# A change to a kernel

A Trainium2 kernel in Tile. Each change is traced through the code before it is run; then its result is given, and at the end why.

## The inputs

The reference program's inputs, by name, type and shape:

~~~text
x: float32 [64, 256, 256]
ctx_1024: float32 [64, 120, 256]
g_xattn: float32 [2]
g_ffn: float32 [2]
L0_xattn_Wq: float32 [1024, 256]
L0_xattn_Wk: float32 [1024, 256]
L0_xattn_Wv: float32 [1024, 256]
L0_xattn_Wo: float32 [256, 1024]
L0_xattn_bo: float32 [256]
L0_ffn_gate_w: float32 [256, 8]
L0_ffn_gate_b: float32 [8]
L0_ffn_expert_w: float32 [8, 256, 256]
L0_ffn_expert_b: float32 [8, 256]
L1_xattn_wq: float32 [256, 256]
L1_xattn_bq: float32 [256]
L1_xattn_wk: float32 [256, 256]
L1_xattn_bk: float32 [256]
L1_xattn_wv: float32 [256, 256]
L1_xattn_bv: float32 [256]
L1_xattn_wo: float32 [256, 256]
L1_xattn_bo: float32 [256]
L1_ffn_router_indices: int32 [512, 2]
L1_ffn_routing_weights: float32 [512, 8]
L1_ffn_gate_up_proj: float32 [8, 256, 512]
L1_ffn_gate_up_proj_bias: float32 [8, 512]
L1_ffn_down_proj: float32 [8, 256, 256]
L1_ffn_down_proj_bias: float32 [8, 256]
~~~

## The kernel

This version passes the check below.

~~~python
from contextlib import ExitStack
import concourse.bass as bass
import concourse.tile as tile
from concourse import mybir
from concourse.masks import make_identity
from concourse._compat import with_exitstack
F32 = mybir.dt.float32
I32 = mybir.dt.int32
AF = mybir.ActivationFunctionType
ALU = mybir.AluOpType
AX = mybir.AxisListType
P = 128
D = 256
NQ = 256
NK = 120
NB = 2
NT = NB * NQ // P
TOK = NB * NQ
CTX = NB * NK
H0, D0 = 16, 64
H1, D1 = 16, 16
NC0 = H0 * D0 // P
NE = 8
VW = 2 * D1
EPS = 1e-5
THRESHOLD = 0.1
ALPHA = 1.702
LIMIT = 7.0
@with_exitstack
def kernel_body(
    ctx: ExitStack,
    tc: tile.TileContext,
    x,
    ctxT,
    g,
    wqT0,
    wkT0,
    wvT0,
    woT0,
    bo0,
    gate_w,
    gate_b,
    expert_w,
    expert_b,
    wq1,
    bq1,
    wk1,
    bk1,
    wv1,
    bv1,
    wo1,
    bo1,
    ridx,
    rw,
    gu_w,
    gu_b,
    dn_w,
    dn_b,
    out,
    n_groups,
):
    nc = tc.nc
    PSUM = bass.MemoryType.PSUM
    const = ctx.enter_context(tc.tile_pool(name="const", bufs=1))
    wp = ctx.enter_context(tc.tile_pool(name="weights", bufs=1))
    xp = ctx.enter_context(tc.tile_pool(name="x", bufs=3))
    cp = ctx.enter_context(tc.tile_pool(name="ctx", bufs=3))
    lnp = ctx.enter_context(tc.tile_pool(name="ln", bufs=2))
    xnp = ctx.enter_context(tc.tile_pool(name="xn", bufs=1))
    t4 = ctx.enter_context(tc.tile_pool(name="t4", bufs=4))
    qp = ctx.enter_context(tc.tile_pool(name="q", bufs=2))
    kp = ctx.enter_context(tc.tile_pool(name="k", bufs=2))
    vp = ctx.enter_context(tc.tile_pool(name="v", bufs=2))
    exp_f = ctx.enter_context(tc.tile_pool(name="exp_f", bufs=4))
    exp_b = ctx.enter_context(tc.tile_pool(name="exp_b", bufs=4))
    atp = ctx.enter_context(tc.tile_pool(name="attnT", bufs=6))
    aop = ctx.enter_context(tc.tile_pool(name="ao", bufs=1))
    bdp = ctx.enter_context(tc.tile_pool(name="bd", bufs=2))
    sm = ctx.enter_context(tc.tile_pool(name="small", bufs=4))
    ps_s = ctx.enter_context(tc.tile_pool(name="ps_s", bufs=2, space=PSUM))
    ps_m = ctx.enter_context(tc.tile_pool(name="ps_m", bufs=4, space=PSUM))
    def mm_psum():
        return ps_m.tile([P, 512], F32, tag="mm", name="mm")
    def t_psum():
        return ps_m.tile([P, 512], F32, tag="mm", name="tp")
    xv = x.rearrange("(b p c) d -> p b (c d)", p=P, c=NQ // P)
    ov = out.rearrange("(b p c) d -> p b (c d)", p=P, c=NQ // P)
    ctxv = ctxT.rearrange("(k p) n -> p k n", p=P)
    def load_group(gi):
        xt = xp.tile([P, NT, D], F32, tag="x", name="xt")
        nc.sync.dma_start(
            out=xt.rearrange("p (b c) d -> p b (c d)", b=NB),
            in_=xv[:, gi * NB : (gi + 1) * NB, :],
        )
        ct = cp.tile([P, 2, CTX], F32, tag="ct", name="ct")
        nc.sync.dma_start(out=ct, in_=ctxv[:, :, gi * CTX : (gi + 1) * CTX])
        return xt, ct
    first = load_group(0)
    def weight(ap, name, k):
        n = ap.shape[-1]
        t = wp.tile([P, k, n], F32, tag=name, name=name)
        nc.sync.dma_start(out=t, in_=ap.rearrange("(k p) n -> p k n", p=P))
        return t
    def rows(ap, name):
        n = ap.shape[-1]
        t = const.tile([P, n], F32, tag=name, name=name)
        nc.sync.dma_start(out=t, in_=ap.partition_broadcast(P))
        return t
    def plain(ap, name, dtype=F32):
        t = const.tile(list(ap.shape), dtype, tag=name, name=name)
        nc.sync.dma_start(out=t, in_=ap)
        return t
    ident = const.tile([P, P], F32, tag="ident", name="ident")
    make_identity(nc, ident)
    mhalf = const.tile([P, NT], F32, tag="mhalf", name="mhalf")
    nc.gpsimd.memset(mhalf, -0.5)
    wk0_s = weight(wkT0, "wk0", 2)
    wv0_s = weight(wvT0, "wv0", 2)
    wq0_s = weight(wqT0, "wq0", 2)
    g_s = rows(g, "g")
    bo0_s = rows(bo0, "bo0")
    wo0_s = weight(woT0, "wo0", NC0)
    gw_s = weight(gate_w, "gw", 2)
    gb_s = rows(gate_b, "gb")
    ew_s = wp.tile([P, 2, NE, D], F32, tag="ew", name="ew")
    for k in range(2):
        nc.sync.dma_start(
            out=ew_s[:, k], in_=expert_w[:, k * P : (k + 1) * P, :].rearrange("e p n -> p e n")
        )
    def padded(ap, name):
        t = const.tile([P, ap.shape[-1]], F32, tag=name, name=name)
        nc.gpsimd.memset(t, 0.0)
        nc.sync.dma_start(out=t[: ap.shape[0], :], in_=ap)
        return t
    eb_s = padded(expert_b, "eb")
    wT = const.tile([P, TOK], F32, tag="wT", name="wT")
    nc.gpsimd.memset(wT, 0.0)
    wq1_s = weight(wq1, "wq1", 2)
    wk1_s = weight(wk1, "wk1", 2)
    wv1_s = weight(wv1, "wv1", 2)
    wo1_s = weight(wo1, "wo1", 2)
    bq1_s = plain(bq1, "bq1")
    bk1_s = plain(bk1, "bk1")
    bv1_s = rows(bv1, "bv1")
    bo1_s = rows(bo1, "bo1")
    tg = const.tile([P, 4], F32, tag="tg", name="tg")
    nc.scalar.activation(tg, g_s, AF.Tanh)
    tg_x0, tg_x1, tg_f0, tg_f1 = (tg[:, i : i + 1] for i in range(4))
    nc.vector.tensor_scalar(bo0_s, bo0_s, tg_x0, None, ALU.mult)
    nc.vector.tensor_scalar(bo1_s, bo1_s, tg_x1, None, ALU.mult)
    hmask8 = const.tile([P, 8], F32, tag="hmask8", name="hmask8")
    nc.gpsimd.memset(hmask8, 1.0)
    nc.gpsimd.affine_select(
        out=hmask8, in_=hmask8, compare_op=ALU.is_ge, fill=0.0,
        base=0, pattern=[[-D1, 8]], channel_multiplier=1,
    )
    nc.gpsimd.affine_select(
        out=hmask8, in_=hmask8, compare_op=ALU.is_ge, fill=0.0,
        base=D1 - 1, pattern=[[D1, 8]], channel_multiplier=-1,
    )
    hmask = const.tile([P, 4], F32, tag="hmask", name="hmask")
    nc.gpsimd.tensor_tensor(hmask, hmask8[:, :4], hmask8[:, 4:], ALU.add)
    vsp = []
    for i in range(2):
        t = const.tile([NK, NB, H1 // 2, 2 * VW], F32, tag=f"vsp{i}", name=f"vsp{i}")
        nc.gpsimd.memset(t, 0.0)
        vsp.append(t)
    def layernorm_T(xt):
        st = lnp.tile([P, NT, 6], F32, tag="st", name="st")
        mv = lnp.tile([P, NT, 2], F32, tag="mv", name="mv")
        for t in range(NT):
            nc.vector.bn_stats(out=st[:, t, :], in_=xt[:, t, :])
            nc.vector.bn_aggr(out=mv[:, t, :], in_=st[:, t, :])
        rstd = lnp.tile([P, NT], F32, tag="rstd", name="rstd")
        nc.gpsimd.tensor_scalar(rstd, mv[:, :, 1], EPS, None, ALU.add)
        nc.gpsimd.tensor_tensor(rstd, rstd, mhalf, ALU.pow)
        yield 0.5
        xn = xnp.tile([P, NT, D], F32, tag="xn", name="xn")
        for t in range(NT):
            nc.vector.tensor_scalar(
                xn[:, t, :], xt[:, t, :], mv[:, t, 0:1], rstd[:, t : t + 1],
                ALU.subtract, ALU.mult,
            )
        yield 0.5
        xnT = t4.tile([P, 2, TOK], F32, tag="t4", name="xnT")
        for k in range(2):
            tp = t_psum()
            for t in range(NT):
                nc.tensor.transpose(
                    tp[:, t * P : (t + 1) * P], xn[:, t, k * P : (k + 1) * P], ident
                )
            nc.scalar.copy(xnT[:, k, :], tp)
            yield 0.5
        return xnT
    def softmax(sp, scale, pool):
        sv = sp[:, :, : 4 * NK].rearrange("p j (c n) -> p j c n", n=NK)
        mx = sm.tile([P, 2, 4], F32, tag="mx", name="mx")
        nc.vector.tensor_reduce(mx, sv, AX.X, ALU.max)
        ex = pool.tile([P, 2, 4, NK], F32, tag="ex", name="ex")
        nc.vector.tensor_tensor(
            ex, sv, mx.unsqueeze(3).to_broadcast([P, 2, 4, NK]), ALU.subtract
        )
        nc.scalar.activation(ex, ex, AF.Exp, scale=scale)
        s = sm.tile([P, 2, 4], F32, tag="sum", name="sum")
        nc.vector.tensor_reduce(s, ex, AX.X, ALU.add)
        nc.vector.reciprocal(s, s)
        nc.gpsimd.tensor_tensor(
            ex, ex, s.unsqueeze(3).to_broadcast([P, 2, 4, NK]), ALU.mult
        )
        return ex
    def transposed(exs, c):
        tp = t_psum()
        for j in range(2):
            for t in range(2):
                o = (j * 2 + t) * P
                nc.tensor.transpose(tp[:NK, o : o + P], exs[t][:, j, c, :], ident)
        aT = atp.tile([NK, 2, NQ], F32, tag="aT", name="aT")
        nc.scalar.copy(aT.rearrange("p j n -> p (j n)"), tp[:NK, :])
        return aT
    def project_out(xt, ts, aoT, w, n, gate):
        ps = mm_psum()
        for i in range(2):
            for c in range(n):
                nc.tensor.matmul(
                    ps[:, i * D : (i + 1) * D],
                    lhsT=aoT[:, c, i * P : (i + 1) * P],
                    rhs=w[:, c, :],
                    start=(c == 0),
                    stop=(c == n - 1),
                )
            if n > 2 and i == 0:
                yield 0.43 * n
        xs = xt[:, ts : ts + 2, :].rearrange("p t d -> p (t d)")
        nc.vector.scalar_tensor_tensor(xs, ps, gate, xs, ALU.mult, ALU.add)
        yield 0.43 * n
    def add_bias(xt, gated_bias):
        nc.gpsimd.tensor_tensor(
            xt, xt, gated_bias.unsqueeze(1).to_broadcast([P, NT, D]), ALU.add
        )
    def context0(ct):
        kT = kp.tile([P, NC0, CTX], F32, tag="kT", name="kT", bufs=1)
        for c2 in range(NC0 // 2):
            ps = mm_psum()
            for i in range(2):
                c = c2 * 2 + i
                for k in range(2):
                    nc.tensor.matmul(
                        ps[:, i * CTX : (i + 1) * CTX],
                        lhsT=wk0_s[:, k, c * P : (c + 1) * P],
                        rhs=ct[:, k, :],
                        start=(k == 0),
                        stop=(k == 1),
                    )
            nc.scalar.copy(
                kT[:, c2 * 2 : c2 * 2 + 2, :].rearrange("p c n -> p (c n)"), ps[:, : 2 * CTX]
            )
            yield 1.6
        vs = []
        for b in range(NB):
            v = vp.tile([NK, H0 * D0], F32, tag="v0", name="v0")
            for n in range(2):
                ps = mm_psum()
                for k in range(2):
                    nc.tensor.matmul(
                        ps[:NK, :],
                        lhsT=ct[:, k, b * NK : (b + 1) * NK],
                        rhs=wv0_s[:, k, n * 512 : (n + 1) * 512],
                        start=(k == 0),
                        stop=(k == 1),
                    )
                nc.scalar.copy(v[:, n * 512 : (n + 1) * 512], ps[:NK, :])
                yield 1.7
            vs.append(v)
        return kT, vs
    def attention0(xt, xnT, kT, vs):
        nch = NC0 // 2
        def queries(b, hf):
            qT = qp.tile([P, nch, NQ], F32, tag="qT", name="qT")
            for c2 in range(nch // 2):
                ps = mm_psum()
                for i in range(2):
                    c = hf * nch + c2 * 2 + i
                    for k in range(2):
                        nc.tensor.matmul(
                            ps[:, i * NQ : (i + 1) * NQ],
                            lhsT=wq0_s[:, k, c * P : (c + 1) * P],
                            rhs=xnT[:, k, b * NQ : (b + 1) * NQ],
                            start=(k == 0),
                            stop=(k == 1),
                        )
                nc.scalar.copy(
                    qT[:, c2 * 2 : c2 * 2 + 2, :].rearrange("p c n -> p (c n)"), ps
                )
                yield 1.7
            return qT
        def scores(b, hf, qT):
            exs = []
            for t in range(2):
                sp = ps_s.tile([P, 2, 512], F32, tag="sp", name="sp")
                for ci in range(nch):
                    for j in range(2):
                        r = slice(j * D0, (j + 1) * D0)
                        nc.tensor.matmul(
                            sp[:, j, ci * NK : (ci + 1) * NK],
                            lhsT=qT[r, ci, t * P : (t + 1) * P],
                            rhs=kT[r, hf * nch + ci, b * NK : (b + 1) * NK],
                            start=True,
                            stop=True,
                        )
                exs.append(softmax(sp, D0**-0.5, exp_f))
                yield 0.9
            return exs
        def attend(b, hf, exs, aoT):
            for c2 in range(nch // 2):
                aTs = []
                for i in range(2):
                    aTs.append(transposed(exs, c2 * 2 + i))
                    yield 0.45
                ps = mm_psum()
                for i in range(2):
                    for j in range(2):
                        h = 2 * (hf * nch + c2 * 2 + i) + j
                        nc.tensor.matmul(
                            ps[j * D0 : (j + 1) * D0, i * NQ : (i + 1) * NQ],
                            lhsT=vs[b][:, h * D0 : (h + 1) * D0],
                            rhs=aTs[i][:, j, :],
                            start=True,
                            stop=True,
                        )
                c = hf * nch + c2 * 2
                nc.scalar.copy(
                    aoT[:, c : c + 2, :], ps.rearrange("p (i n) -> p i n", i=2)
                )
                yield 1.2
        def finish(b, hf, exs):
            yield from attend(b, hf, exs, aoT[b])
            if hf == 1:
                yield from project_out(xt, b * 2, aoT[b], wo0_s, NC0, tg_x0)
        add_bias(xt, bo0_s)
        aoT = {}
        before = None
        for b in range(NB):
            aoT[b] = aop.tile([P, NC0, NQ], F32, tag="ao0", name="ao0")
            for hf in range(2):
                qT = yield from queries(b, hf)
                exs = yield from scores(b, hf, qT)
                if before is not None:
                    yield from finish(*before)
                before = (b, hf, exs)
        yield from finish(*before)
    def add_weighted_bias(xt, w, bias):
        tp = t_psum()
        for t in range(NT):
            nc.tensor.transpose(tp[:NE, t * P : (t + 1) * P], w[:, t, :], ident)
        nc.scalar.copy(wT[:NE, :], tp[:NE, :])
        yield 0.5
        for tt in range(NT // 2):
            ps = mm_psum()
            for i in range(2):
                t = tt * 2 + i
                nc.tensor.matmul(
                    ps[:, i * D : (i + 1) * D],
                    lhsT=wT[:, t * P : (t + 1) * P],
                    rhs=bias,
                    start=True,
                    stop=True,
                )
            xs = xt[:, tt * 2 : tt * 2 + 2, :].rearrange("p t d -> p (t d)")
            nc.vector.tensor_tensor(xs, ps, xs, ALU.add)
            yield 0.9
    def ffn0(xt):
        xnT = yield from layernorm_T(xt)
        ps = mm_psum()
        for t in range(NT):
            for k in range(2):
                nc.tensor.matmul(
                    ps[:, t * NE : (t + 1) * NE],
                    lhsT=xnT[:, k, t * P : (t + 1) * P],
                    rhs=gw_s[:, k, :],
                    start=(k == 0),
                    stop=(k == 1),
                )
        full = [P, NT, NE]
        w = sm.tile(full, F32, tag="w", name="w")
        s = sm.tile([P, NT], F32, tag="ws", name="ws")
        z = sm.tile([P, NT], F32, tag="wz", name="wz")
        wide = s.unsqueeze(2).to_broadcast(full)
        nc.vector.tensor_tensor(
            w, ps[:, : NT * NE].rearrange("p (t e) -> p t e", t=NT),
            gb_s.unsqueeze(1).to_broadcast(full), ALU.add,
        )
        nc.vector.tensor_reduce(s, w, AX.X, ALU.max)
        nc.vector.tensor_tensor(w, w, wide, ALU.subtract)
        nc.scalar.activation(w, w, AF.Exp)
        yield 1.8
        nc.vector.tensor_reduce(s, w, AX.X, ALU.add)
        nc.vector.reciprocal(s, s)
        nc.vector.tensor_tensor(w, w, wide, ALU.mult)
        nc.vector.scalar_tensor_tensor(w, w, THRESHOLD, w, ALU.is_ge, ALU.mult)
        nc.vector.tensor_reduce(s, w, AX.X, ALU.add)
        nc.vector.tensor_scalar(z, s, 0.0, None, ALU.is_equal)
        nc.vector.tensor_tensor(s, s, z, ALU.add)
        nc.vector.reciprocal(s, s)
        nc.vector.tensor_tensor(w, w, wide, ALU.mult)
        nc.vector.tensor_scalar(w, w, tg_f0, None, ALU.mult)
        yield 1.0
        for t in range(NT):
            for e2 in range(NE // 2):
                ps = mm_psum()
                for k in range(2):
                    nc.tensor.matmul(
                        ps,
                        lhsT=xnT[:, k, t * P : (t + 1) * P],
                        rhs=ew_s[:, k, e2 * 2 : e2 * 2 + 2, :].rearrange("p e n -> p (e n)"),
                        start=(k == 0),
                        stop=(k == 1),
                    )
                for i in range(2):
                    e = e2 * 2 + i
                    nc.vector.scalar_tensor_tensor(
                        xt[:, t, :], ps[:, i * D : (i + 1) * D], w[:, t, e : e + 1],
                        xt[:, t, :], ALU.mult, ALU.add,
                    )
                yield 1.7
            if t == 0:
                yield from add_weighted_bias(xt, w, eb_s)
    def context1(ct, v):
        ps = mm_psum()
        for m in range(2):
            for k in range(2):
                nc.tensor.matmul(
                    ps[:, m * CTX : (m + 1) * CTX],
                    lhsT=wk1_s[:, k, m * P : (m + 1) * P],
                    rhs=ct[:, k, :],
                    start=(k == 0),
                    stop=(k == 1),
                )
        kT = kp.tile([P, 2, CTX], F32, tag="kT1", name="kT1", bufs=1)
        for m in range(2):
            nc.scalar.activation(
                kT[:, m, :], ps[:, m * CTX : (m + 1) * CTX], AF.Identity,
                bias=bk1_s[:, m : m + 1],
            )
        yield 1.6
        ps = mm_psum()
        for b in range(NB):
            for k in range(2):
                nc.tensor.matmul(
                    ps[:NK, b * D : (b + 1) * D],
                    lhsT=ct[:, k, b * NK : (b + 1) * NK],
                    rhs=wv1_s[:, k, :],
                    start=(k == 0),
                    stop=(k == 1),
                )
        pv = ps[:NK, :].rearrange("p (b r i d) -> p b r i d", b=NB, i=2, d=D1)
        bv = bv1_s[:NK, :].rearrange("p (r i d) -> p r i d", i=2, d=D1)
        for i in range(2):
            for b in range(NB):
                o = i * (VW + D1)
                nc.vector.tensor_tensor(
                    v[:, b, :, o : o + D1], pv[:, b, :, i, :], bv[:, :, i, :], ALU.add
                )
        yield 1.7
        return kT
    def attention1(xt, kT, v):
        xnT = yield from layernorm_T(xt)
        qT = t4.tile([P, 2, TOK], F32, tag="t4", name="qT1")
        for m in range(2):
            ps = mm_psum()
            for k in range(2):
                nc.tensor.matmul(
                    ps,
                    lhsT=wq1_s[:, k, m * P : (m + 1) * P],
                    rhs=xnT[:, k, :],
                    start=(k == 0),
                    stop=(k == 1),
                )
            nc.scalar.activation(qT[:, m, :], ps, AF.Identity, bias=bq1_s[:, m : m + 1])
            yield 1.7
        aoT = t4.tile([P, 2, TOK], F32, tag="t4", name="ao1")
        add_bias(xt, bo1_s)
        def scores(b, m):
            kbd = bdp.tile([P, 4, NK], F32, tag="kbd", name="kbd")
            nc.gpsimd.tensor_tensor(
                kbd,
                kT[:, m, b * NK : (b + 1) * NK].unsqueeze(1).to_broadcast([P, 4, NK]),
                hmask.unsqueeze(2).to_broadcast([P, 4, NK]),
                ALU.mult,
            )
            exs = []
            for t in range(2):
                o = b * NQ + t * P
                sp = ps_s.tile([P, 2, 512], F32, tag="sp", name="sp")
                for j in range(2):
                    r = slice(j * 64, (j + 1) * 64)
                    nc.tensor.matmul(
                        sp[:, j, : 4 * NK],
                        lhsT=qT[r, m, o : o + P],
                        rhs=kbd[r].rearrange("p h n -> p (h n)"),
                        start=True,
                        stop=True,
                    )
                exs.append(softmax(sp, D1**-0.5, exp_b))
                yield 0.8
            return exs
        def attend(b, m, exs):
            aTs = []
            for c in range(4):
                aTs.append(transposed(exs, c))
                yield 0.45
            ps = mm_psum()
            for c in (0, 2, 1, 3):
                for j in range(2):
                    r, i = j * 2 + c // 2, c % 2
                    nc.tensor.matmul(
                        ps[r * VW : (r + 1) * VW, :NQ],
                        lhsT=v[:, b, m * 4 + r, i * VW : (i + 1) * VW],
                        rhs=aTs[c][:, j, :],
                        start=(i == 0),
                        stop=(i == 1),
                    )
            nc.scalar.copy(aoT[:, m, b * NQ : (b + 1) * NQ], ps[:, :NQ])
            yield 1.2
        def finish(b, m, exs):
            yield from attend(b, m, exs)
            if m == 1:
                yield from project_out(
                    xt, b * 2, aoT[:, :, b * NQ : (b + 1) * NQ], wo1_s, 2, tg_x1
                )
        before = None
        for b in range(NB):
            for m in range(2):
                exs = yield from scores(b, m)
                if before is not None:
                    yield from finish(*before)
                before = (b, m, exs)
        yield from finish(*before)
    def ffn1(xt):
        shape = [P, NT, NE]
        idx = sm.tile([P, NT, 2], I32, tag="idx", name="idx", bufs=1)
        rws = sm.tile(shape, F32, tag="rws", name="rws", bufs=1)
        for b in range(NB):
            tb = slice(b * NQ, (b + 1) * NQ)
            nc.sync.dma_start(
                out=idx[:, b * 2 : b * 2 + 2, :], in_=ridx[tb, :].rearrange("(p c) k -> p c k", p=P)
            )
            nc.sync.dma_start(
                out=rws[:, b * 2 : b * 2 + 2, :], in_=rw[tb, :].rearrange("(p c) e -> p c e", p=P)
            )
        gub_s = plain(gu_b, "gub")
        dnb_s = padded(dn_b, "dnb")
        lane_i = sm.tile([P, NE], I32, tag="lane_i", name="lane_i", bufs=1)
        nc.gpsimd.iota(lane_i, pattern=[[1, NE]], base=0, channel_multiplier=0)
        lane = sm.tile([P, NE], F32, tag="lane", name="lane", bufs=1)
        nc.vector.tensor_copy(lane, lane_i)
        idxf = sm.tile([P, NT, 2], F32, tag="idxf", name="idxf", bufs=1)
        nc.vector.tensor_copy(idxf, idx)
        w = sm.tile(shape, F32, tag="w1", name="w1", bufs=1)
        hit = sm.tile(shape, F32, tag="hit", name="hit", bufs=1)
        for k, o in enumerate((w, hit)):
            nc.vector.tensor_tensor(
                o, lane.unsqueeze(1).to_broadcast(shape),
                idxf[:, :, k : k + 1].to_broadcast(shape), ALU.is_equal,
            )
        nc.vector.tensor_tensor(w, w, hit, ALU.add)
        nc.vector.tensor_tensor(w, w, rws, ALU.mult)
        nc.vector.tensor_scalar(w, w, tg_f1, None, ALU.mult)
        xnT = yield from layernorm_T(xt)
        yield from add_weighted_bias(xt, w, dnb_s)
        for e in range(NE):
            gu = exp_b.tile([P, 2, 2, D], F32, tag="ex", name="gu")
            nc.sync.dma_start(out=gu, in_=gu_w[e].rearrange("(k p) s n -> p k s n", p=P))
            dn = cp.tile([P, 2, D], F32, tag="ct", name="dn")
            nc.sync.dma_start(out=dn, in_=dn_w[e].rearrange("(k p) n -> p k n", p=P))
            hT = t4.tile([P, 2, TOK], F32, tag="t4", name="hT")
            for m in range(2):
                pss = []
                for s in range(2):
                    ps = mm_psum()
                    for k in range(2):
                        nc.tensor.matmul(
                            ps,
                            lhsT=gu[:, k, s, m * P : (m + 1) * P],
                            rhs=xnT[:, k, :],
                            start=(k == 0),
                            stop=(k == 1),
                        )
                    pss.append(ps)
                gate = atp.tile([P, TOK], F32, tag="aT", name="gate")
                up = atp.tile([P, TOK], F32, tag="aT", name="up")
                sig = atp.tile([P, TOK], F32, tag="aT", name="sig")
                nc.vector.tensor_scalar(
                    gate, pss[0], gub_s[:, e, 0, m : m + 1], LIMIT, ALU.add, ALU.min
                )
                nc.vector.tensor_scalar(
                    up, pss[1], gub_s[:, e, 1, m : m + 1], LIMIT, ALU.add, ALU.min
                )
                nc.vector.tensor_scalar(up, up, -LIMIT, 1.0, ALU.max, ALU.add)
                nc.scalar.activation(sig, gate, AF.Sigmoid, scale=ALPHA)
                nc.vector.tensor_tensor(gate, gate, sig, ALU.mult)
                nc.vector.tensor_tensor(hT[:, m, :], up, gate, ALU.mult)
                yield 3.4
            for tt in range(NT // 2):
                ps = mm_psum()
                for i in range(2):
                    t = tt * 2 + i
                    for m in range(2):
                        nc.tensor.matmul(
                            ps[:, i * D : (i + 1) * D],
                            lhsT=hT[:, m, t * P : (t + 1) * P],
                            rhs=dn[:, m, :],
                            start=(m == 0),
                            stop=(m == 1),
                        )
                for i in range(2):
                    t = tt * 2 + i
                    nc.vector.scalar_tensor_tensor(
                        xt[:, t, :], ps[:, i * D : (i + 1) * D], w[:, t, e : e + 1],
                        xt[:, t, :], ALU.mult, ALU.add,
                    )
                yield 1.7
    def front(xt, ct):
        xnT = yield from layernorm_T(xt)
        kT, vs = yield from context0(ct)
        yield from attention0(xt, xnT, kT, vs)
    def back(gi, xt, ct):
        kT = yield from context1(ct, vsp[gi % 2])
        yield from ffn0(xt)
        yield from attention1(xt, kT, vsp[gi % 2])
        if gi == 0:
            yield from ffn1(xt)
        nc.sync.dma_start(
            out=ov[:, gi * NB : (gi + 1) * NB, :],
            in_=xt.rearrange("p (b c) d -> p b (c d)", b=NB),
        )
    def together(*stages):
        live = [[0.0, i, g, total] for i, (g, total) in enumerate(stages)]
        while live:
            s = min(live)
            try:
                s[0] += next(s[2]) / s[3]
            except StopIteration:
                live.remove(s)
    FRONT, BACK, FIRST = 66.0, 63.0, 105.0
    loaded = {0: first}
    for gi in range(n_groups + 1):
        stages = []
        if gi + 1 < n_groups:
            loaded[gi + 1] = load_group(gi + 1)
        if gi > 0:
            stages.append((back(gi - 1, *loaded.pop(gi - 1)), FIRST if gi == 1 else BACK))
        if gi < n_groups:
            stages.append((front(*loaded[gi]), FRONT))
        together(*stages)
def _laid_out(i):
    import numpy as np
    c = np.ascontiguousarray
    a = {k: np.asarray(v) for k, v in i.items()}
    def columns(v):
        return c(v.reshape(-1, P).T)
    gu = a["L1_ffn_gate_up_proj"]
    gub = a["L1_ffn_gate_up_proj_bias"]
    return {
        "x": c(a["x"].reshape(-1, D)),
        "ctxT": c(a["ctx_1024"].reshape(-1, D).T),
        "g": np.concatenate([a["g_xattn"], a["g_ffn"]]),
        "wqT0": c(a["L0_xattn_Wq"].T),
        "wkT0": c(a["L0_xattn_Wk"].T),
        "wvT0": c(a["L0_xattn_Wv"].T),
        "woT0": c(a["L0_xattn_Wo"].T),
        "bo0": c(a["L0_xattn_bo"]),
        "gate_w": c(a["L0_ffn_gate_w"]),
        "gate_b": c(a["L0_ffn_gate_b"]),
        "expert_w": c(a["L0_ffn_expert_w"]),
        "expert_b": c(a["L0_ffn_expert_b"]),
        "wq1": c(a["L1_xattn_wq"]),
        "bq1": columns(a["L1_xattn_bq"]),
        "wk1": c(a["L1_xattn_wk"]),
        "bk1": columns(a["L1_xattn_bk"]),
        "wv1": c(a["L1_xattn_wv"]),
        "bv1": c(a["L1_xattn_bv"]),
        "wo1": c(a["L1_xattn_wo"]),
        "bo1": c(a["L1_xattn_bo"]),
        "ridx": c(a["L1_ffn_router_indices"]),
        "rw": c(a["L1_ffn_routing_weights"]),
        "gu_w": c(gu.reshape(NE, D, D, 2).transpose(0, 1, 3, 2)),
        "gu_b": c(gub.reshape(NE, 2, P, 2).transpose(2, 0, 3, 1)),
        "dn_w": c(a["L1_ffn_down_proj"]),
        "dn_b": c(a["L1_ffn_down_proj_bias"]),
    }
def _program(arrays, n_tokens, n_groups):
    import concourse.bacc as bacc
    nc = bacc.Bacc("TRN2", target_bir_lowering=False, num_devices=1)
    args = [
        nc.dram_tensor(f"in_{k}", v.shape, mybir.dt.from_np(v.dtype), kind="ExternalInput").ap()
        for k, v in arrays.items()
    ]
    args.append(nc.dram_tensor("out_x", (n_tokens, D), F32, kind="ExternalOutput").ap())
    with tile.TileContext(nc) as tc:
        kernel_body(tc, *args, n_groups=n_groups)
    return nc
def kernel(**inputs):
    from concourse.bass_utils import run_bass_kernel_spmd
    arrays = _laid_out(inputs)
    n = arrays["x"].shape[0]
    nc = _program(arrays, n, n // TOK)
    r = run_bass_kernel_spmd(nc, [{f"in_{k}": v for k, v in arrays.items()}], core_ids=[0])
    return r.results[0]["out_x"].reshape(n // NQ, NQ, D)
~~~

## The check

Each version is built for the chip and then run in the instruction-level simulator with its race detector on. The run must end, and the outputs must be finite and agree with the reference within bounds. A version can fail by a data race, a semaphore race, a deadlock, NaN or inf, wrong values, a read of memory that it has not written, or a refusal by the build. The simulator fills memory that was never written with NaN and refuses most reads of bytes that still belong to an earlier tile. Tile gives a tile its slot at its first write; tiles of one tag take their slots in the order in which the code first writes them, while other ready work may be reordered; a deadlock over slots is found when the kernel is built. The race detector takes semaphore waits and drains, with what follows from them, as order. Queue order serves between TensorE's matmuls and transposes, except in the row-tile case below; on another engine it does not order a compute instruction's write after an earlier compute instruction's read, whatever the distance. It also counts as data races, when nothing orders them, two engines on one PSUM bank and 32-partition quadrant, reads included; two matmuls from different row tiles of one tiling mode into one bank and quadrant; and two Pool instructions in which different Q7 cores both read or both write the same 16 partitions, the cores being counted from each operand's start partition. A wait on an engine's compute instruction covers its earlier compute instructions. Most reads of SBUF or PSUM bytes last written under another tensor's name are refused, padding included.

## Change 1, to the kernel above

~~~diff
--- before.py
+++ after.py
@@ -22,6 +22,7 @@
 NC0 = H0 * D0 // P
 NE = 8
 VW = 2 * D1
+EW = 32
 EPS = 1e-5
 THRESHOLD = 0.1
 ALPHA = 1.702
@@ -120,21 +121,27 @@
     g_s = rows(g, "g")
     bo0_s = rows(bo0, "bo0")
     wo0_s = weight(woT0, "wo0", NC0)
-    gw_s = weight(gate_w, "gw", 2)
-    gb_s = rows(gate_b, "gb")
+    gw_s = wp.tile([P, 2, EW], F32, tag="gw", name="gw")
+    nc.gpsimd.memset(gw_s, 0.0)
+    nc.sync.dma_start(out=gw_s[:, :, :NE], in_=gate_w.rearrange("(k p) n -> p k n", p=P))
+    gb_s = const.tile([P, 1], F32, tag="gb", name="gb")
+    nc.gpsimd.memset(gb_s, 0.0)
+    for t in range(NT):
+        nc.sync.dma_start(out=gb_s[t * EW : t * EW + NE, :], in_=gate_b)
     ew_s = wp.tile([P, 2, NE, D], F32, tag="ew", name="ew")
     for k in range(2):
         nc.sync.dma_start(
             out=ew_s[:, k], in_=expert_w[:, k * P : (k + 1) * P, :].rearrange("e p n -> p e n")
         )
-    def padded(ap, name):
+    def strips(ap, name):
         t = const.tile([P, ap.shape[-1]], F32, tag=name, name=name)
         nc.gpsimd.memset(t, 0.0)
-        nc.sync.dma_start(out=t[: ap.shape[0], :], in_=ap)
+        for o in range(0, P, EW):
+            nc.sync.dma_start(out=t[o : o + ap.shape[0], :], in_=ap)
         return t
-    eb_s = padded(expert_b, "eb")
-    wT = const.tile([P, TOK], F32, tag="wT", name="wT")
-    nc.gpsimd.memset(wT, 0.0)
+    eb_s = strips(expert_b, "eb")
+    w_s = const.tile([P, NT, EW], F32, tag="w_s", name="w_s")
+    nc.gpsimd.memset(w_s, 0.0)
     wq1_s = weight(wq1, "wq1", 2)
     wk1_s = weight(wk1, "wk1", 2)
     wv1_s = weight(wv1, "wv1", 2)
@@ -350,47 +357,48 @@
         yield from finish(*before)
     def add_weighted_bias(xt, w, bias):
         tp = t_psum()
-        for t in range(NT):
-            nc.tensor.transpose(tp[:NE, t * P : (t + 1) * P], w[:, t, :], ident)
-        nc.scalar.copy(wT[:NE, :], tp[:NE, :])
-        yield 0.5
-        for tt in range(NT // 2):
-            ps = mm_psum()
-            for i in range(2):
-                t = tt * 2 + i
+        nc.tensor.transpose(tp[:, :P], w.rearrange("p t e -> p (t e)"), ident)
+        wT = lnp.tile([P, P], F32, tag="wT", name="wT")
+        nc.scalar.copy(wT, tp[:, :P])
+        yield 0.2
+        pss = [mm_psum() for _ in range(2)]
+        for i in range(2):
+            for h in range(2):
+                t = h * 2 + i
+                r = slice(t * EW, (t + 1) * EW)
                 nc.tensor.matmul(
-                    ps[:, i * D : (i + 1) * D],
-                    lhsT=wT[:, t * P : (t + 1) * P],
-                    rhs=bias,
-                    start=True,
-                    stop=True,
-                )
-            xs = xt[:, tt * 2 : tt * 2 + 2, :].rearrange("p t d -> p (t d)")
-            nc.vector.tensor_tensor(xs, ps, xs, ALU.add)
-            yield 0.9
+                    pss[h][:, i * D : (i + 1) * D], lhsT=wT[r, :], rhs=bias[r, :],
+                    start=True, stop=True,
+                )
+        for h in range(2):
+            xs = xt[:, h * 2 : h * 2 + 2, :].rearrange("p t d -> p (t d)")
+            nc.vector.tensor_tensor(xs, pss[h], xs, ALU.add)
+        yield 1.2
     def ffn0(xt):
         xnT = yield from layernorm_T(xt)
         ps = mm_psum()
-        for t in range(NT):
-            for k in range(2):
+        for k in range(2):
+            for t in range(NT):
                 nc.tensor.matmul(
-                    ps[:, t * NE : (t + 1) * NE],
-                    lhsT=xnT[:, k, t * P : (t + 1) * P],
-                    rhs=gw_s[:, k, :],
+                    ps[t * EW : (t + 1) * EW, :P],
+                    lhsT=gw_s[:, k, :],
+                    rhs=xnT[:, k, t * P : (t + 1) * P],
                     start=(k == 0),
                     stop=(k == 1),
                 )
+        lg = lnp.tile([P, P], F32, tag="lg", name="lg")
+        nc.scalar.activation(lg, ps[:, :P], AF.Identity, bias=gb_s)
+        yield 0.6
+        tp = t_psum()
+        nc.tensor.transpose(tp[:, :P], lg, ident)
+        logits = tp[:, :P].rearrange("p (t e) -> p t e", t=NT)[:, :, :NE]
         full = [P, NT, NE]
-        w = sm.tile(full, F32, tag="w", name="w")
+        w = w_s[:, :, :NE]
         s = sm.tile([P, NT], F32, tag="ws", name="ws")
         z = sm.tile([P, NT], F32, tag="wz", name="wz")
         wide = s.unsqueeze(2).to_broadcast(full)
-        nc.vector.tensor_tensor(
-            w, ps[:, : NT * NE].rearrange("p (t e) -> p t e", t=NT),
-            gb_s.unsqueeze(1).to_broadcast(full), ALU.add,
-        )
-        nc.vector.tensor_reduce(s, w, AX.X, ALU.max)
-        nc.vector.tensor_tensor(w, w, wide, ALU.subtract)
+        nc.vector.tensor_reduce(s, logits, AX.X, ALU.max)
+        nc.vector.tensor_tensor(w, logits, wide, ALU.subtract)
         nc.scalar.activation(w, w, AF.Exp)
         yield 1.8
         nc.vector.tensor_reduce(s, w, AX.X, ALU.add)
@@ -423,7 +431,7 @@
                     )
                 yield 1.7
             if t == 0:
-                yield from add_weighted_bias(xt, w, eb_s)
+                yield from add_weighted_bias(xt, w_s, eb_s)
     def context1(ct, v):
         ps = mm_psum()
         for m in range(2):
@@ -548,14 +556,16 @@
                 out=rws[:, b * 2 : b * 2 + 2, :], in_=rw[tb, :].rearrange("(p c) e -> p c e", p=P)
             )
         gub_s = plain(gu_b, "gub")
-        dnb_s = padded(dn_b, "dnb")
+        dnb_s = strips(dn_b, "dnb")
         lane_i = sm.tile([P, NE], I32, tag="lane_i", name="lane_i", bufs=1)
         nc.gpsimd.iota(lane_i, pattern=[[1, NE]], base=0, channel_multiplier=0)
         lane = sm.tile([P, NE], F32, tag="lane", name="lane", bufs=1)
         nc.vector.tensor_copy(lane, lane_i)
         idxf = sm.tile([P, NT, 2], F32, tag="idxf", name="idxf", bufs=1)
         nc.vector.tensor_copy(idxf, idx)
-        w = sm.tile(shape, F32, tag="w1", name="w1", bufs=1)
+        w_r = sm.tile([P, NT, EW], F32, tag="w1", name="w1", bufs=1)
+        nc.gpsimd.memset(w_r, 0.0)
+        w = w_r[:, :, :NE]
         hit = sm.tile(shape, F32, tag="hit", name="hit", bufs=1)
         for k, o in enumerate((w, hit)):
             nc.vector.tensor_tensor(
@@ -566,7 +576,7 @@
         nc.vector.tensor_tensor(w, w, rws, ALU.mult)
         nc.vector.tensor_scalar(w, w, tg_f1, None, ALU.mult)
         xnT = yield from layernorm_T(xt)
-        yield from add_weighted_bias(xt, w, dnb_s)
+        yield from add_weighted_bias(xt, w_r, dnb_s)
         for e in range(NE):
             gu = exp_b.tile([P, 2, 2, D], F32, tag="ex", name="gu")
             nc.sync.dma_start(out=gu, in_=gu_w[e].rearrange("(k p) s n -> p k s n", p=P))
~~~

### Trace

1. Hunks in order.
- `EW = 32`: strip width, with NT·EW = 128.
- `gw_s` becomes [P,2,32], zeroed, with columns :8 loaded. `gb_s` becomes [P,1], zeroed, with four DMAs from `gate_b` into partitions 32t..32t+7.
- `padded` becomes `strips` (four copies at partitions 0/32/64/96). The const `wT` goes; const `w_s` [P,4,32] arrives, zeroed.
- `add_weighted_bias`: one transpose, `wT` [P,P] from `lnp`, two "mm" tiles `pss`, four K=32 matmuls, two adds.
- `ffn0`: transposed gate matmuls into PSUM partition strips, `lg`, one transpose, `logits` read from PSUM, `w` a view of `w_s`.
- The call passes `w_s`.
- `ffn1`: `dnb_s` by `strips`, `w_r` [P,4,32] with tag "w1", `w` a view of it, and the call passes `w_r`.

2. Constant loads. Each `nc.gpsimd.memset` precedes the DMA into the same tile in code order, and Tile tracks that write-after-write. All memset operands start at partition 0 and cover 128 partitions, so no two Q7 cores share 16 partitions. `gw_s[:, :, :NE]` is [128,2,8] against `gate_w` rearranged to [128,2,8]. `strips` writes `t[o:o+8,:]` from `expert_b` [8,256], with o = 0, 32, 64, 96; rows 8..31 of each strip stay 0.0.

3. The `gb_s` DMA. The destination `gb_s[t*EW : t*EW+NE, :]` is [8,1]. `_laid_out` is unchanged: `"gate_b": c(a["L0_ffn_gate_b"])`. The old use `rows(gate_b, ...)` with `partition_broadcast` and the later [P,NT,NE] broadcast point to a one-dimensional vector of 8. So an [8] source meets an [8,1] destination: equal element counts, unequal rank. Whether `dma_start` takes that is in lines not printed, and the Trainium skill does not say. It stays a possible refusal. If taken, partition 32t+e holds `gate_b[e]`.

4. Gate matmuls. `lhsT=gw_s[:, k, :]` is K=128, M=32; `rhs` is [128,128]; the output is `ps[t*32:(t+1)*32, :128]`, one bank.
- k=0, t=0: start, quadrant 0. t=1: start, quadrant 1. t=3: start, quadrant 3.
- k=1, t=0..3: accumulate.
Do four open groups in one bank clear each other's bits? The Trainium skill, "PSUM — Partial Sum Buffer", states that a first matmul clears bits for the bank times the quadrants it writes, and that groups in different quadrants are independent. Each group owns one quadrant, so the k=1 pass finds its bits set and adds. All four use the full 128 rows, one row tile. Partitions 32t+8..32t+31 receive zeros from the zero columns of `gw_s`, so `ps[:, :P]` is wholly written.

5. Logits. `nc.scalar.activation(lg, ps[:, :P], AF.Identity, bias=gb_s)` gives lg[32t+e, p] = logit + bias, with a [128,1] fp32 bias. The transpose gives tp[p, 32t+e]. `logits` as [P,4,32][:, :, :8] is token tile t, expert e, matching the old `w` layout. `tensor_reduce(s, logits, ...)` has one PSUM input, and `tensor_tensor(w, logits, wide, ...)` has one PSUM and one SBUF input. Both readers of `tp` are on VectorE, after the transpose by a tracked dependency. The slot is free before the `yield 1.8`.

6. `w_s` across groups. Only columns :8 of each strip are rewritten, and 8..31 keep the memset zeros under the same name. Group g+1's subtract writes `w_s` after group g's reads (the transpose on TensorE, pointer scalars on VectorE); it is a single tile, so Tile records the write-after-read. `w_r` is zeroed in `ffn1` before the view writes, once, for gi = 0. No unwritten byte reaches `w.rearrange("p t e -> p (t e)")`, which is applied to the full contiguous tile.

7. Values in `add_weighted_bias`. wT[32t+e, p] = w[p,t,e]. `lhsT=wT[r,:]` and `rhs=bias[r,:]` both start at partition 32t, K=32. The result is Σe w[p,t,e]·bias[e,:], padding adding 0·0. It goes to `pss[h][:, i*256:(i+1)*256]` with t = 2h+i, and `xs = xt[:, 2h:2h+2, :]` has tile 2h+i at column i·256. The indices agree, and every matmul has start and stop.

8. Row tiles and banks there. Each `pss[h]` is [128,512] fp32, 2 KiB, one bank. The loops by hand:
- i=0, h=0: t=0, rows 0..31, bank A, columns 0..255
- i=0, h=1: t=2, rows 64..95, bank B, columns 0..255
- i=1, h=0: t=1, rows 32..63, bank A, columns 256..511
- i=1, h=1: t=3, rows 96..127, bank B, columns 256..511

M is 128 (`wT[r, :]`), so each matmul writes all four quadrants. Bank A is thus written from row tile 0 and row tile 32, both in the 32-row by 128-column mode, and bank B from row tiles 64 and 96. The same PSUM page quotes that different row tiles cannot access one bank at the same time and that software must synchronise them; it reports an error for two such writes into one bank and quadrant, and disjoint columns are no exemption.

9. What orders the first and third matmul? Both are TensorE instructions, which Tile leaves to queue order, and the check says queue order does not serve across row tiles. The t=2 matmul between them is neither a wait nor a drain. Could a semaphore wait on the third cover the first? The third reads `wT` and `bias`, whose producers (ScalarE copy, DMAs, memset) precede the first matmul, and it writes a tile whose slot the first already took. A wait that covers the first matmul must follow from its completion. The only consumer of `pss[0]` is the VectorE add, which comes after all four. There is no `yield` between the four, so no matmul of the `front` stage is traced among them. The pair is unordered, and so are t=2 and t=3 on bank B.

10. Contrast with the passing `scores`: `sp[:, j, ...]` has 512 fp32 per j, so row tile j·64 always lands in its own bank. The old bias matmuls had K=128. The new block is the first to put two row tiles in one bank. It is first reached in `ffn0` of group 0, after t == 0.

11. Slots and space. The two `pss` tiles are written and read within one step, with the adds before `yield 1.2`; `tp` is released by the copy before `yield 0.2`. The pool has four "mm" slots, and `project_out` in `front` holds one across a yield, leaving three for two. No cycle forms. SBUF gains `wT` and `lg` (2×512 B each), `w_s` 512 B and small growth in `gw_s` and `w_r`, and loses the 2 KiB const `wT`: growth near 1 KiB, no total needed. The changed yield weights move only the interleaving.

12. Weighing. Values, zero padding and accumulation bits close in steps 4 to 7. The rank mismatch of step 3 would come first, at build, but it rests on unprinted behaviour and is only possible. The conflict of steps 8 and 9 follows from the printed lines, with no wait between the pairs. The forecast is a data race: `pss[0]` written by the matmuls for t=0 and t=1 from different row tiles into one bank and quadrant, in the first `add_weighted_bias`.

Verdict before the run: it fails with a data race (chance of passing: 7 in 100).

### Result

The version failed with a data race.

~~~text
PsumBankConflict: PSUM bank conflict (core 0): PE WRITE(mm_820) and the earlier PE WRITE(mm_820) both use PSUM bank 6, partitions 0-31, and nothing orders them: the earlier instruction is PE instruction #317 and engine PE is only synchronized with PE instructions through #316. PSUM collision: two Tensor Engine matmuls from different row tiles (stationary operands at SBUF partitions 0 and 32, tiling mode 32x128) write the same PSUM bank quadrant (partitions 0-127 and 0-127) without ordering. The PE array runs different row tiles of one tiling mode concurrently; on trn2 this is NRT error 1004 (PSUM_COLLISION) at 4 or more fp32 columns per matmul and silently wrong sums at 1-2 columns.
Prior Instruction I-822 :  PE Matmult wait:S[Activation_49]>=65 out=[dt.float32@mm_820_set:[[512, 128], [1, 256]]] in=[dt.float32@eb_144_set:[[256, 32], [1, 256]], dt.float32@wT_818_set:[[128, 32], [1, 128]]] start_tensor_calc=True stop_tensor_calc=True tile_size=(32, 128) tile_position=(0, 0)  update:S[PE_49]++1
Current Instruction I-824 :  PE Matmult wait:S[DMAHW0_49]>=48 out=[dt.float32@mm_820_set+256:[[512, 128], [1, 256]]] in=[dt.float32@eb_144_set+8192:[[256, 32], [1, 256]], dt.float32@wT_818_set+4096:[[128, 32], [1, 128]]] start_tensor_calc=True stop_tensor_calc=True tile_size=(32, 128) tile_position=(32, 0)  update:S[PE_49]++1
~~~

## Trying a fix

Steps 8 and 9 found this: I-822 and I-824 read eb_144 and wT_818 at partitions 0 and 32 and write mm_820 at columns 0 and 256, bank 6. PE instruction #317 is unordered. Each row tile needs its own PSUM tile.

~~~diff
--- before.py
+++ after.py
@@ -362,16 +362,11 @@
         nc.scalar.copy(wT, tp[:, :P])
         yield 0.2
-        pss = [mm_psum() for _ in range(2)]
-        for i in range(2):
-            for h in range(2):
-                t = h * 2 + i
-                r = slice(t * EW, (t + 1) * EW)
-                nc.tensor.matmul(
-                    pss[h][:, i * D : (i + 1) * D], lhsT=wT[r, :], rhs=bias[r, :],
-                    start=True, stop=True,
-                )
-        for h in range(2):
-            xs = xt[:, h * 2 : h * 2 + 2, :].rearrange("p t d -> p (t d)")
-            nc.vector.tensor_tensor(xs, pss[h], xs, ALU.add)
+        for t in range(NT):
+            ps = mm_psum()
+            r = slice(t * EW, (t + 1) * EW)
+            nc.tensor.matmul(
+                ps[:, :D], lhsT=wT[r, :], rhs=bias[r, :], start=True, stop=True
+            )
+            nc.vector.tensor_tensor(xt[:, t, :], ps[:, :D], xt[:, t, :], ALU.add)
         yield 1.2
     def ffn0(xt):
~~~

Each row tile now writes its own one-bank tile, and a reused slot waits for the VectorE add that read it, so no two row tiles meet unordered in a bank. The new risk is slot pressure: four "mm" tiles instead of two, while project_out may hold one of four slots. Each add needs only its own matmul, so a slot always comes free. A fault hidden behind the first in later code, such as ffn1, remains possible but looks small. Chance of passing: 90 in 100.

The patched version passed the check.

The run confirms that the pair is gone and that no other fault shows; the patched version was not run on a chip. The patch cures the fault: all four row tiles stay, each with its own one-bank PSUM tile, and where a slot is reused the later matmul waits for the add that read it. It fills half of each bank, splits two adds into four and may make a matmul wait for a slot. "Each add needs only its own matmul" is false: it also needs the earlier writes of `xt[:, t, :]`.

## Why change 1 failed

The rule comes from the Trainium skill, "PSUM — Partial Sum Buffer": different row tiles must not write one bank at once, and software has to order them. The earlier kernel was safe because its bias matmuls used all 128 rows, which is one row tile. A chip would be harmed where two such writes overlap: that page reports error 1004 from 4 fp32 columns per matmul, and these have 256.

The trace in hindsight. The forecast was right. Steps 8 and 9 decided it. Their second pair, t=2 and t=3 on `pss[1]`, is not reported, and the patched version's loop removes it as well.

One number is off. Step 11's "growth near 1 KiB" leaves out the removed `sm` tile `w`, four slots of 128 B. The recount is 2048 + 512 + 192 + 384 − 2048 − 512 = 576 B per partition, before padding and `gb_s`.

Step 3 rested on unprinted builder behaviour and left the doubt open. The result settles it: the build took the `gb_s` DMA, since the run reached the simulator.

To carry over. When a change shrinks a matmul's K to a strip of partitions, list the start partition of `lhsT` and the PSUM tile for every loop trip. Matmuls from two row tiles of one tiling mode that write one bank and quadrant need a cure such as separate PSUM tiles, an order between them by a wait or a drain, or a merge into one matmul, even at disjoint columns.
